# A change to a kernel

A Trainium2 kernel in raw Bass. Each change is traced through the code before it is run; then its result is given, and at the end why.

## The inputs

From the reference program:

~~~python
kernel_name = 'mk_adj_ffn_d1_adj_r2_9081e8'
_drawn_inputs = setup_inputs
def setup_inputs(seed: int=0):
    np.random.seed(seed)
    _w = jnp.asarray
    def _rec_inputs():
        import jax
        import jax.numpy as jnp
        _gk = jax.random.key(seed)
        x = -0.0002928 + 1 * jax.random.normal(jax.random.fold_in(_gk, 1), (32, 256, 128), jnp.float32)
        _a = jax.random.bernoulli(jax.random.fold_in(_gk, 2), 0.015625, (32, 256, 256))
        adj = _a.astype(jnp.int32)
        return (x, adj)
    x, adj = _rec_inputs()
    def _L0_gnn_setup():
        import jax, jax.numpy as jnp
        import numpy as np
        NEG_INF = -1000000000.0
        LEAKY_SLOPE = 0.2
        key = jax.random.key(seed)
        k1, k2, k3, k4 = jax.random.split(key, 4)
        B, N, D_in, D_out = (8, 1024, 128, 128)
        x = jax.random.normal(k1, (B, N, D_in), dtype=jnp.float32)
        adj_matrix = jax.random.randint(k2, (B, N, N), 0, 2, dtype=jnp.int32)
        W = jax.random.normal(k3, (D_out, D_in), dtype=jnp.float32) / np.sqrt(D_in)
        a = jax.random.normal(k4, (1, 2 * D_out), dtype=jnp.float32) / np.sqrt(2 * D_out)
        return {'x': x, 'adj_matrix': adj_matrix, 'W': W, 'a': a}
    _L0_gnn_all = _L0_gnn_setup()
    _L0_gnn_in = {k: v for k, v in _L0_gnn_all.items() if k in ('W', 'a')}
    del _L0_gnn_all
    def _L0_ffn_setup():
        import jax, jax.numpy as jnp
        import numpy as np
        TOP_K = 2
        key = jax.random.key(seed)
        ks = jax.random.split(key, 4)
        B, L, D, H, E = (8, 2048, 128, 512, 8)
        s = 0.02
        return {'x': jax.random.normal(ks[0], (B, L, D), jnp.float32), 'Wg': jax.random.normal(ks[1], (D, E), jnp.float32) * s, 'bg': jnp.zeros((E,), jnp.float32), 'W1': jax.random.normal(ks[2], (E, D, H), jnp.float32) * s, 'b1': jnp.zeros((E, H), jnp.float32), 'W2': jax.random.normal(ks[3], (E, H, D), jnp.float32) * s, 'b2': jnp.zeros((E, D), jnp.float32)}
    _L0_ffn_all = _L0_ffn_setup()
    _L0_ffn_in = {k: v for k, v in _L0_ffn_all.items() if k in ('Wg', 'bg', 'W1', 'b1', 'W2', 'b2')}
    del _L0_ffn_all
    return {'x': x, 'adj': adj, 'L0_gnn_W': _L0_gnn_in['W'], 'L0_gnn_a': _L0_gnn_in['a'], 'L0_ffn_Wg': _L0_ffn_in['Wg'], 'L0_ffn_bg': _L0_ffn_in['bg'], 'L0_ffn_W1': _L0_ffn_in['W1'], 'L0_ffn_b1': _L0_ffn_in['b1'], 'L0_ffn_W2': _L0_ffn_in['W2'], 'L0_ffn_b2': _L0_ffn_in['b2']}
def setup_inputs(seed=0):
    import zlib
    import numpy as np
    out = dict(_drawn_inputs(seed))
    spreads = {'L0_ffn_bg': (0.0, 0.1), 'L0_ffn_b1': (0.0, 0.548), 'L0_ffn_b2': (0.0, 0.1)}
    factors = {}
    for name, (base, spread) in spreads.items():
        noise = np.random.default_rng([zlib.crc32(name.encode()), seed]).standard_normal(out[name].shape)
        drawn = base * np.exp(spread * noise) if base else spread * noise
        out[name] = jnp.asarray(drawn.astype(out[name].dtype))
    for name, factor in factors.items():
        out[name] = (out[name] * factor).astype(out[name].dtype)
    return out
~~~

## The kernel

This version passes the check below. Parts that the changes do not touch are left out, as marked.

~~~python
from contextlib import ExitStack
import concourse.bass as bass
from concourse import mybir
F32 = mybir.dt.float32
F16 = mybir.dt.float16
BF16 = mybir.dt.bfloat16
I32 = mybir.dt.int32
U32 = mybir.dt.uint32
ALU = mybir.AluOpType
ACT = mybir.ActivationFunctionType
AX = mybir.AxisListType.X
RMAX = bass.bass_isa.ReduceOp.max
P = 128
EPS = 1e-5
SLOPE = 0.2
MASKED = -1e30
REJECT = -3e38
X_SCALE = 1024.0
FAR = 1 << 20
def graph_moe(nc, x, adj, W, a, Wg, bg, W1, b1, W2, b2, out):
    B, N, D = x.shape
    E, _, H = W1.shape
    TOK = B * N
    TT = TOK // P
    GT = N // P
    G = 4
    BT = G * GT
    Q = G // 2
    NB = B // G
    C = H // P
    T = 256
    TH = T // P
    NT = 2 * TOK // T + E
    XS = 8
    NT += -NT % XS
    SPARE = NT - 2 * TOK // T
    RS = TOK + T
    ROW = D + 1
    FC = 8
    FT = TT // FC
    YS = 4
    assert D == P and GT == 2 and C == 4
    x_v = x.rearrange("b (t p) d -> p (b t) d", p=P)
    out_v = out.rearrange("b (t p) d -> p (b t) d", p=P)
    adj_v = adj.rearrange("b (t p) j -> p (b t) j", p=P)
    rows_d = nc.dram_tensor("expert_rows", [E * RS + SPARE * T, ROW], F32).ap()
    y_d = nc.dram_tensor("expert_out", [2 * TOK, D], F32).ap()
    y_v = y_d.rearrange("(k t p) d -> p k t d", k=2, p=P)
    with ExitStack() as ctx:
        def sb(name, shape, dt=F32):
            return ctx.enter_context(nc.sbuf_tensor(name, shape, dt))
        def sem(name):
            return ctx.enter_context(nc.semaphore(name))
        bank = [ctx.enter_context(nc.psum_tensor(f"bank{i}", [P, 512], F32)) for i in range(8)]
# ... lines 55 to 58 left out
        before = sb("before", [P, P])
# ... lines 60 to 85 left out
        X = sb("X", [P, TT, D])
        adj_sb = sb("adj_sb", [P, BT, N], I32)
        S = sb("S", [P, BT, N])
# ... lines 89 to 97 left out
        h_sb = sb("h_sb", [P, G, GT, D + 1])
# ... lines 99 to 134 left out
        XL = sb("XL", [P, XS, TH, ROW])
# ... lines 136 to 158 left out
        s_ts1 = sem("s_ts1")
        s_hr = sem("s_hr")
        s_h = sem("s_h")
        s_mask = sem("s_mask")
        s_s = sem("s_s")
# ... lines 164 to 205 left out
        s_va = sem("s_va")
        s_vr = sem("s_vr")
        s_vt = sem("s_vt")
        T_BANK = bank[0]
        HB = [bank[1], bank[2]]
        PT = [bank[3], bank[4]]
        AR = [bank[5], bank[6]]
        MISC = bank[7]
        LOGITS = MISC[:, 64:64 + BT * E]
        RANK = MISC[:, 128:128 + BT * E]
        COUNT = MISC[:, 192:192 + E]
        TB = [bank[0], bank[7]]
        Z = [[bank[1], bank[2]], [bank[3], bank[4]]]
        Y = [bank[5], bank[6]]
        def experts(eng, s, n):
            return nc.values_load_multi_w_load_instructions(
                expert_of[0:1, bass.ds(s, n)], [eng.engine], min_val=0, max_val=E - 1,
                skip_runtime_bounds_check_because="the tile table is cut off at E - 1")[1]
# ... lines 224 to 226 left out
            def load_x(b):
                sp.dma_start(X[:, bass.ds(b * BT, BT), :], x_v[:, bass.ds(b * BT, BT), :]).then_inc(s_x, 16)
            def load_adj(b):
                sp.dma_start(adj_sb[:, :, :], adj_v[:, bass.ds(b * BT, BT), :]).then_inc(s_adj, 16)
# ... lines 231 to 252 left out
                             filler[:, 0:TH, :]).then_inc(s_filled, 16)
            sp.wait_ge(s_filled, 16 * (E + 1))
            sp.wait_ge(s_scat, 16 * 2 * BT * NB)
            def load(s, k, wait):
                if wait is not None:
                    sp.wait_ge(s_ysc[k % 4], wait)
                    sp.sem_inc(s_sturn, 1)
                row = sp.value_load(row_of[0:1, bass.ds(s, 1)], min_val=0, max_val=E * RS + SPARE * T - T)
                sp.dma_start(XL[:, k, :, :], rows_d[bass.ds(row, T), :].rearrange("(h p) r -> p h r", p=P)
                             ).then_inc(s_load[k], 16)
            for k in range(XS):
                load(k, k, None)
            with sp.Fori(1, NT // XS) as r:
                for k in range(XS):
                    load(r * XS + k, k, r * (XS // 4 * 16 * TH) + (k // 4 + 1 - XS // 4) * 16 * TH)
            for k in range(4):
                sp.wait_ge(s_ysc[k], 16 * TH * NT // 4)
            def load_y(q, k):
                for c in range(2):
                    sp.dma_start(yf[:, k, c, :, :], y_v[:, c, bass.ds(q * FT, FT), :]).then_inc(s_yl[k], 16)
            for k in range(YS):
                load_y(k, k)
            with sp.Fori(1, FC // YS) as r:
                for k in range(YS):
                    sp.wait_ge(s_fin, r * YS + (k + 1 - YS))
                    load_y(r * YS + k, k)
        @block.gpsimd
        def _(pool):
            pool.memset(ident[:, :], 0.0)
            pool.memset(ones[:, :], 1.0)
            pool.memset(picks_before[:, :], 0.0)
            pool.memset(filler[:, :, 0:D], 0.0)
            pool.iota(filler[:, :, D:D + 1].bitcast(U32), pattern=[[0, SPARE * TH], [0, 1]], base=FAR,
                      channel_multiplier=0).then_inc(s_const, 1)
            pool.wait_ge(s_const, 1)
            pool.affine_select(out=ident[:, :], in_=ident[:, :], compare_op=ALU.not_equal, fill=1.0, base=0,
                               pattern=[[-1, P]], channel_multiplier=1)
            pool.affine_select(out=before[:, :], in_=ones[:, :], compare_op=ALU.is_gt, fill=0.0, base=0,
                               pattern=[[1, P]], channel_multiplier=-1)
            pool.iota(ramp[:, :, :], pattern=[[0, BT], [-1, E]], base=E, channel_multiplier=0,
                      allow_small_or_imprecise_dtypes=True)
            pool.iota(region[:, :, :], pattern=[[0, BT], [RS, E]], base=0, channel_multiplier=0,
                      allow_small_or_imprecise_dtypes=True)
            pool.iota(y_row[:, :, :], pattern=[[TOK, 2], [P, TT]], base=0, channel_multiplier=1)
            pool.iota(tau[:, :], pattern=[[1, NT]], base=0, channel_multiplier=0,
                      allow_small_or_imprecise_dtypes=True).then_inc(s_const, 1)
            pool.wait_ge(s_amax, 1)
            pool.partition_all_reduce(wmax_all[:, :], wmax[:, :], P, RMAX).then_inc(s_gmax, 1)
            with pool.Fori(0, NB) as b:
                for c, ready in enumerate((s_pack, s_pack2)):
                    pool.wait_ge(ready, b + 1)
                    pool.sem_inc(s_turn, 1)
                    for t in range(BT):
                        pool.indirect_dma_start(
                            rows_d[:, :], bass.IndirectOffsetOnAxis(ap=target[:, c, t:t + 1], axis=0),
                            pack[:, c, t, :], None).then_inc(s_scat, 16)
                pool.wait_ge(s_wsc, b + 1)
                pool.sem_inc(s_turn, 1)
                for n, (full, hi, lo) in enumerate(((w1f, w1h, w1l), (w2f, w2h, w2l))):
                    at = bass.ds(b * H, H)
                    last = pool.tensor_tensor(lo[:, at], full[:, at], hi[:, at], ALU.subtract)
                last.then_inc(s_wlo, 1)
                pool.wait_ge(s_scat, b * (16 * 2 * BT) + 16 * 2 * BT)
                pool.sem_inc(s_packfree, 1)
            with pool.Fori(0, NT // XS) as r:
                for k in range(XS):
                    pool.wait_ge(s_ys, r * XS + (k + 1))
                    pool.sem_inc(s_turn, 1)
                    for half in range(TH):
                        pool.indirect_dma_start(
                            y_d[:, :],
                            bass.IndirectOffsetOnAxis(ap=XL[:, k, half, D:D + 1].bitcast(U32), axis=0),
                            y_sb[:, k % 4, half * P:(half + 1) * P], None,
                            bounds_check=2 * TOK - 1, oob_is_err=False).then_inc(s_ysc[k % 4], 16)
        @block.scalar
        def _(act):
            act.dma_start(b1_in[E * C:, :], a.rearrange("o (s p) -> (o s) p", p=P)).then_inc(s_wl, 16)
            act.dma_start(bg_rep[:, :], bg.rearrange("(o e) -> o e", o=1).broadcast_to([P, E])).then_inc(s_wl, 16)
            act.dma_start(b2_rep[:, :], b2.rearrange("(o e) d -> o (e d)", o=1).broadcast_to([P, E * D])
                          ).then_inc(s_wl, 16)
            act.wait_ge(s_const, 2)
            act.dma_start(rows_d[E * RS:E * RS + SPARE * T, :].rearrange("(h p) r -> p h r", p=P),
                          filler[:, :, :]).then_inc(s_filled, 16)
            def normalise(b, q):
                act.wait_ge(s_rstd, b + 1)
                act.sem_inc(s_aturn, 1)
                for t in range(q * 2 * GT, (q + 1) * 2 * GT):
                    last = act.activation(xn[:, t, :], X[:, bass.ds(b * BT + t, 1), :], ACT.Identity,
                                          bias=shift[:, t:t + 1], scale=rstd[:, 0, t:t + 1])
                last.then_inc(s_xn, 1)
            def turned_first(i, q):
                act.wait_ge(s_t1, i * Q + (q + 1))
                act.activation(xnT[:, 2 * q:2 * q + 2, :], T_BANK[:, :].rearrange("p (g n) -> p g n", g=2), ACT.Copy
                               ).then_inc(s_ts1, 1)
            def turned_probs(j, g):
                act.wait_ge(s_pt, j * G + (g + 1))
                act.activation(pT[:, g, :], PT[g % 2][:, :], ACT.Copy).then_inc(s_pts, 1)
            def copy_h(i, g):
                act.wait_ge(s_hr, i * G + (g + 1))
                act.activation(h_sb[:, g, :, :], HB[g % 2][:, 0:GT * (D + 1)].rearrange("p (t d) -> p t d", t=GT),
                               ACT.Copy).then_inc(s_h, 1)
            def add_left(i):
                act.wait_ge(s_negm, i + 1)
                for g in range(G):
                    for t in range(g * GT, (g + 1) * GT):
                        last = act.activation(S[:, t, :], S[:, t, :], ACT.Identity,
                                              bias=h_sb[:, g, t % GT, D:])
                    last.then_inc(s_sum, 1)
            def probs(i, g):
                act.wait_ge(s_leaky, i * G + (g + 1))
                for t in range(g * GT, (g + 1) * GT):
                    last = act.activation(S[:, t, :], S[:, t, :], ACT.Exp, bias=negm[:, t:t + 1],
                                          accum_out=psum_p[:, t:t + 1])
                last.then_inc(s_p, 1)
            def turned_second(j, q):
                act.wait_ge(s_t2, j * Q + (q + 1))
                act.activation(xn2T[:, 2 * q:2 * q + 2, :], HB[q][:, :].rearrange("p (g n) -> p g n", g=2), ACT.Copy
                               ).then_inc(s_ts2, 1)
            def second_pack(j):
                act.wait_ge(s_pack, j + 1)
                act.activation(pack[:, 1, :, 0:D], pack[:, 0, :, 0:D], ACT.Copy).then_inc(s_pack2, 1)
            def high_rows(l):
                act.wait_ge(s_packfree, l + 1)
                act.wait_ge(s_xn2, l * G + G)
                act.activation(pack[:, 0, :, 0:D // 2].bitcast(F16), xn2[:, :, :], ACT.Copy, scale=X_SCALE
                               ).then_inc(s_phi, 1)
            def high_weights(e):
                for n, (full, hi) in enumerate(((w1f, w1h), (w2f, w2h))):
                    last = act.activation(hi[:, bass.ds(e * H, H)], full[:, bass.ds(e * H, H)], ACT.Copy,
                                          scale=scale[:, n:n + 1])
                last.then_inc(s_whi, 1)
            def scaled_weights(e):
                act.wait_ge(s_whi, e + 1)
                act.sem_inc(s_aturn, 1)
                for n, full in enumerate((w1f, w2f)):
                    last = act.activation(full[:, bass.ds(e * H, H)], full[:, bass.ds(e * H, H)], ACT.Copy,
                                          scale=scale[:, n:n + 1])
                last.then_inc(s_wsc, 1)
            def batch(i, j, l, more):
                if i is not None:
                    turned_first(i, 1)
                    copy_h(i, 0)
                    copy_h(i, 1)
                if j is not None:
                    high_weights(j)
                if i is not None:
                    copy_h(i, 2)
                    copy_h(i, 3)
                if l is not None:
                    high_rows(l)
                if j is not None:
                    scaled_weights(j)
                if i is not None:
                    add_left(i)
                    for g in range(G + 1):
                        if g < G:
                            probs(i, g)
                        if g >= 1:
                            turned_probs(i, g - 1)
                if more:
                    normalise(i + 1, 0)
                if j is not None:
                    turned_second(j, 0)
                if more:
                    normalise(i + 1, 1)
                    turned_first(i + 1, 0)
                if j is not None:
                    turned_second(j, 1)
                if l is not None:
                    second_pack(l)
            normalise(0, 0)
            normalise(0, 1)
            turned_first(0, 0)
            batch(0, None, None, True)
            act.wait_ge(s_scale, 1)
            batch(1, 0, None, True)
            with act.Fori(2, NB - 1) as i:
                batch(i, i - 1, i - 2, True)
            batch(NB - 1, NB - 2, NB - 3, False)
            batch(None, NB - 1, NB - 2, False)
            high_rows(NB - 1)
            second_pack(NB - 1)
            act.activation(gap[:, :], gap[:, :], ACT.Exp).then_inc(s_egap, 1)
            act.wait_ge(s_tab, 1)
            def turned_tile(s, k):
                act.wait_ge(s_tt, s + 1)
                act.activation(xT[:, k % 2, :], TB[k % 2][:, 0:T].bitcast(F16), ACT.Copy).then_inc(s_tts, 1)
            def gelu(s, k, e, wait):
                k %= 2
                for c in range(C):
                    if c % 2 == 0:
                        act.wait_ge(s_z, s * 2 + (c // 2 + 1))
                        if wait:
                            act.wait_ge(s_split, s * 2 + (c // 2 - 3))
                        act.sem_inc(s_aturn, 1)
                    ins = act.activation(hid[:, k, c * T:(c + 1) * T], Z[k][c // 2][:, (c % 2) * T:(c % 2 + 1) * T],
                                         ACT.Gelu, bias=b1T[:, bass.ds(e * C + c, 1)], scale=inv[:, 0:1])
                    if c % 2 == 1:
                        ins.then_inc(s_g, 1)
            def tiles_of(s0, wait, last):
                es = experts(act, s0, 4)
                for k in range(4):
                    if not (last and k == 3):
                        turned_tile(s0 + (k + 1), k + 1)
                    gelu(s0 + k, k, es[k], wait or k >= 2)
            turned_tile(0, 0)
            tiles_of(0, False, False)
            with act.Fori(1, NT // 4 - 1) as r:
                tiles_of(r * 4, True, False)
            tiles_of(NT - 4, True, True)
            with act.Fori(0, FC) as q:
                act.wait_ge(s_fin, q + 1)
                act.dma_start(out_v[:, bass.ds(q * FT, FT), :], X[:, bass.ds(q * FT, FT), :]).then_inc(s_out, 16)
            act.wait_ge(s_out, 16 * FC)
        @block.tensor
        def _(pe):
            pe.wait_ge(s_const, 2)
            pe.wait_ge(s_wl, 16 * 6)
            pe.transpose(T_BANK[:, 0:D], w_in[:, :], ident[:, :])
            pe.transpose(T_BANK[:, 256:256 + E * C + 2], b1_in[:, :], ident[0:E * C + 2, 0:E * C + 2]
                         ).then_inc(s_prep_ps, 1)
            pe.wait_ge(s_prep, 1)
            pe.matmul(T_BANK[:, 128:130], w_in[:, :], b1T[:, E * C:], start=True, stop=True).then_inc(s_prep_ps, 1)
            pe.wait_ge(s_prep, 2)
            def turn_first(i, q):
                pe.wait_ge(s_xn, i * Q + (q + 1))
                if q:
                    pe.wait_ge(s_ts1, i * Q + q)
                for t in range(2 * GT):
                    last = pe.transpose(T_BANK[:, t * P:(t + 1) * P], xn[:, q * 2 * GT + t, :], ident[:, :])
                last.then_inc(s_t1, 1)
            def project(i, g, first):
                pe.wait_ge(s_ts1, i * Q + (g // 2 + 1))
                if g >= 2:
                    pe.wait_ge(s_h, i * G + (g - 1))
                for t in range(GT):
                    pe.matmul(HB[g % 2][:, t * (D + 1):(t + 1) * (D + 1)], xnT[:, g, t * P:(t + 1) * P], wT[:, :],
                              start=True, stop=True)
                if first:
                    if g >= 2:
                        pe.wait_ge(s_s, i * G + (g - 1))
                else:
                    pe.wait_ge(s_x1, (i - 1) * G + (g + 1))
                pe.matmul(AR[g % 2][:, N:2 * N], wr_rep[:, :], xnT[:, g, :], start=True, stop=True
                          ).then_inc(s_hr, 1)
            def turn_probs(j, g):
                pe.wait_ge(s_p, j * G + (g + 1))
                if g >= 2:
                    pe.wait_ge(s_pts, j * G + (g - 1))
                for n in range(GT):
                    for t in range(GT):
                        last = pe.transpose(PT[g % 2][:, n * N + t * P:n * N + (t + 1) * P],
                                            S[:, g * GT + t, n * P:(n + 1) * P], ident[:, :])
                last.then_inc(s_pt, 1)
            def attend(j, g, scores):
                pe.wait_ge(s_pts, j * G + (g + 1))
                pe.wait_ge(s_s, scores)
                for t in range(GT):
                    for n in range(GT):
                        last = pe.matmul(AR[g % 2][:, t * P:(t + 1) * P],
                                         pT[:, g, n * N + t * P:n * N + (t + 1) * P],
                                         h_sb[:, g, n, 0:D], start=(n == 0), stop=(n == GT - 1))
                last.then_inc(s_av, 1)
            def turn_second(j, q):
                pe.wait_ge(s_xn2, j * G + (2 * q + 2))
                for t in range(2 * GT):
                    last = pe.transpose(HB[q][:, t * P:(t + 1) * P], xn2[:, q * 2 * GT + t, :], ident[:, :])
                last.then_inc(s_t2, 1)
            def route(j, g):
                pe.wait_ge(s_ts2, j * Q + (g // 2 + 1))
                for t in range(GT):
                    n = (g * GT + t) * E
                    last = pe.matmul(LOGITS[:, n:n + E], xn2T[:, g, t * P:(t + 1) * P], wg[:, :], start=True, stop=True)
                if g == G - 1:
                    last.then_inc(s_lg, 1)
            def rank(j):
                pe.wait_ge(s_picks, j + 1)
                flat = picks[:, :, :].rearrange("p t e -> p (t e)")
                pe.matmul(RANK[:, :], before16[:, :], flat, start=True, stop=False)
                for t in range(1, BT):
                    pe.matmul(RANK[:, t * E:], ones16[:, :], flat[:, 0:(BT - t) * E], start=False, stop=False)
                pe.matmul(RANK[:, :].rearrange("p (t e) -> p t e", e=E), ones16[:, :],
                          picks_before16[:, :].rearrange("p (o e) -> p o e", o=1).broadcast_to([P, BT, E]),
                          start=False, stop=True).then_inc(s_rank, 1)
            def batch(i, j, l, more):
                if i is not None:
                    project(i, 0, j is None)
                    project(i, 1, j is None)
                    turn_first(i, 1)
                if j is not None:
                    for g in range(2, G):
                        if i is None:
                            pe.wait_ge(s_x1, j * G + (g - 1))
                        attend(j, g, (j + 1) * G + ((g - 1) if i is not None else 0))
                if i is not None:
                    project(i, 2, j is None)
                if l is not None:
                    rank(l)
                if i is not None:
                    project(i, 3, j is None)
                    turn_probs(i, 0)
                    turn_probs(i, 1)
                    for g in range(2):
                        attend(i, g, i * G + (g + 3))
                        turn_probs(i, g + 2)
                if j is not None:
                    for q in range(Q):
                        turn_second(j, q)
                if more:
                    turn_first(i + 1, 0)
                if j is not None:
                    for g in range(G):
                        route(j, g)
            turn_first(0, 0)
            batch(0, None, None, True)
            batch(1, 0, None, True)
            with pe.Fori(2, NB - 1) as i:
                batch(i, i - 1, i - 2, True)
            batch(NB - 1, NB - 2, NB - 3, False)
            batch(None, NB - 1, NB - 2, False)
            rank(NB - 1)
            pe.wait_ge(s_pack, NB)
            pe.matmul(COUNT, ones16[:, :], picks_before16[:, :], start=True, stop=True).then_inc(s_cnt, 1)
            pe.wait_ge(s_tab, 1)
            pe.wait_ge(s_wlo, E)
            def turn_tile(s, k, landed):
                pe.wait_ge(s_load[k], landed)
                parts = XL[:, k, :, :].bitcast(F16)
                tb = TB[k % 2][:, 0:T].bitcast(F16)
                for part in range(2):
                    for half in range(TH):
                        last = pe.transpose(tb[:, part * T + half * P:part * T + (half + 1) * P],
                                            parts[:, half, part * D:(part + 1) * D], ident16[:, :])
                last.then_inc(s_tt, 1)
            def hidden(s, k, e, wait):
                k %= 2
                pe.wait_ge(s_tts, s + 1)
                for c in range(C):
                    if wait and c % 2 == 0:
                        pe.wait_ge(s_g, s * 2 + (c // 2 - 3))
                    z = Z[k][c // 2][:, (c % 2) * T:(c % 2 + 1) * T]
                    hi = w1h[:, bass.ds(e * H + c * P, P)]
                    lo = w1l[:, bass.ds(e * H + c * P, P)]
                    pe.matmul(z, hi, xT[:, k, 0:T], start=True, stop=False)
                    pe.matmul(z, hi, xT[:, k, T:2 * T], start=False, stop=False)
                    last = pe.matmul(z, lo, xT[:, k, 0:T], start=False, stop=True)
                    if c % 2 == 1:
                        last.then_inc(s_z, 1)
            def output(u, k, e, wait):
                k %= 2
                pe.wait_ge(s_split, u * 2 + 2)
                if wait:
                    pe.wait_ge(s_ys, u - 1)
                for half in range(TH):
                    y = Y[k][:, half * P:(half + 1) * P]
                    for c in range(C):
                        at = slice(c * T + half * P, c * T + (half + 1) * P)
                        hi = w2h[:, bass.ds(e * H + c * P, P)]
                        lo = w2l[:, bass.ds(e * H + c * P, P)]
                        pe.matmul(y, hh[:, k, at], hi, start=(c == 0), stop=False)
                        pe.matmul(y, hh[:, k, at], lo, start=False, stop=False)
                        last = pe.matmul(y, hl[:, k, at], hi, start=False, stop=(c == C - 1))
                last.then_inc(s_y, 1)
            turn_tile(0, 0, 16)
            es = experts(pe, 0, XS)
            for s in range(XS):
                if s >= 2:
                    output(s - 2, s - 2, es[s - 2], s >= 4)
                turn_tile(s + 1, (s + 1) % XS, 16 * ((s + 1) // XS + 1))
                hidden(s, s, es[s], s >= 2)
            def tiles_of(r, s0, last):
                for k in range(XS):
                    if k % 4 == 0:
                        es = experts(pe, s0 + k - 2, 6)
                    output(s0 + (k - 2), k, es[k % 4], True)
                    if not (last and k == XS - 1):
                        turn_tile(s0 + (k + 1), (k + 1) % XS, r * 16 + 16 * ((k + 1) // XS + 1))
                    hidden(s0 + k, k, es[k % 4 + 2], True)
            with pe.Fori(1, NT // XS - 1) as r:
                tiles_of(r, r * XS, False)
            tiles_of(NT // XS - 1, NT - XS, True)
            es = experts(pe, NT - 2, 2)
            for k in range(2):
                output(NT - 2 + k, k, es[k], True)
        @block.vector
        def _(dve):
            count = [0]
            def link(ins, sem_, base=0):
                count[0] += 1
                ins.then_inc(sem_, 1)
                dve.wait_ge(sem_, base + count[0])
            dve.sem_inc(s_packfree, 1)
            dve.wait_ge(s_const, 2)
            dve.tensor_copy(ident16[:, :], ident[:, :])
            dve.tensor_copy(ones16[:, :], ones[:, :])
            dve.tensor_copy(before16[:, :], before[:, :])
            dve.memset(picks_before16[:, :], 0.0)
            dve.wait_ge(s_prep_ps, 1)
            dve.tensor_copy(wT[:, 0:D], T_BANK[:, 0:D])
            dve.tensor_copy(b1T[:, :], T_BANK[:, 256:256 + E * C + 2]).then_inc(s_prep, 1)
            dve.wait_ge(s_prep_ps, 2)
            dve.tensor_copy(wT[:, D:], T_BANK[:, 128:129])
            link(dve.tensor_copy(wr[:, :], T_BANK[:, 129:130]), s_v)
            dve.tensor_scalar(wr_rep[:, :], ones[:, :], wr[:, :], None, ALU.mult).then_inc(s_prep, 1)
            class Own:
                def __init__(self, sem_, each):
                    self.sem, self.each = sem_, each
                def begin(self, start):
                    self.start, self.n = start, 0
                def __call__(self, ins):
                    self.n += 1
                    ins.then_inc(self.sem, 1)
                    dve.wait_ge(self.sem, self.start + self.n)
                def end(self):
                    assert self.n == self.each, self.n
            NORM, ATT, ROUT = 15, 2, 17
            norm, att, rout = Own(s_vn, NORM), Own(s_va, ATT), Own(s_vr, ROUT)
            def statistics(which, b):
                for t in range(BT):
                    last = dve.bn_stats(stats[:, which, t, :], X[:, bass.ds(b * BT + t, 1), :])
                return last
            def factors(which, last):
                norm(last)
                dve.sem_inc(s_vturn, 1)
                for w in which:
                    for t in range(BT):
                        last = dve.bn_aggr(mv[:, w, t, :], stats[:, w, t, :])
                norm(last)
                at = slice(which[0], which[-1] + 1)
                var, r, n = mv[:, at, :, 1], rstd[:, at, :], newton[:, at, :]
                norm(dve.tensor_scalar(var, var, EPS, float(1 << 26), ALU.add, ALU.mult))
                norm(dve.tensor_scalar(r.bitcast(I32), var.bitcast(I32), 1, None, ALU.logical_shift_right))
                norm(dve.tensor_scalar(r.bitcast(I32), r.bitcast(I32), -1.0, float(0x5F3759DF), ALU.mult, ALU.add))
                for grown in (1.0, 2.0, 16.0):
                    norm(dve.tensor_tensor(n, r, var, ALU.mult))
                    norm(dve.tensor_tensor(n, n, r, ALU.mult))
                    norm(dve.scalar_tensor_tensor(r, n, 3.0 * grown * grown, r, ALU.subtract, ALU.mult,
                                                  reverse0=True))
                if 0 in which:
                    norm(dve.scalar_tensor_tensor(shift[:, :], mv[:, 0, :, 0], -1.0, rstd[:, 0, :],
                                                  ALU.mult, ALU.mult))
                    dve.sem_inc(s_rstd, 1)
            def mask(i, j, g):
                if g == 0:
                    dve.wait_ge(s_adj, i * 16 + 16)
                if j is not None:
                    dve.wait_ge(s_pt, j * G + (g + 1))
                at = slice(g * GT, (g + 1) * GT)
                dve.tensor_scalar(S[:, at, :], adj_sb[:, at, :], 0.0, MASKED, ALU.is_equal, ALU.mult
                                  ).then_inc(s_mask, 1)
            def right_scores(i, g):
                dve.wait_ge(s_mask, i * G + (g + 1))
                dve.wait_ge(s_h, i * G + (g + 1))
                dve.sem_inc(s_vturn, 1)
                for t in range(g * GT, (g + 1) * GT):
                    last = dve.tensor_tensor_reduce(S[:, t, :], S[:, t, :], AR[g % 2][:, N:2 * N], 1.0, -3e38,
                                                    ALU.add, ALU.max, rmax[:, t:t + 1])
                last.then_inc(s_s, 1)
            def row_maxima(i):
                left = h_sb[:, :, :, D].rearrange("p g t -> p (g t)")
                dve.wait_ge(s_s, i * G + G)
                att(dve.scalar_tensor_tensor(nsum[:, :], rmax[:, :], -1.0, left, ALU.mult, ALU.subtract))
                dve.scalar_tensor_tensor(negm[:, :], nsum[:, :], SLOPE, nsum[:, :], ALU.mult, ALU.min
                                         ).then_inc(s_negm, 1)
            def leaky(i, g):
                dve.wait_ge(s_sum, i * G + (g + 1))
                both = S[:, g * GT:(g + 1) * GT, :]
                dve.scalar_tensor_tensor(both, both, SLOPE, both, ALU.mult, ALU.max).then_inc(s_leaky, 1)
            def residual(j, g):
                dve.wait_ge(s_av, j * G + (g + 1))
                for t in range(g * GT, (g + 1) * GT):
                    xt = X[:, bass.ds(j * BT + t, 1), :].rearrange("p o d -> p (o d)")
                    last = dve.scalar_tensor_tensor(xt, AR[g % 2][:, (t % GT) * P:(t % GT + 1) * P],
                                                    rsum[:, t:t + 1], xt, ALU.mult, ALU.add)
                last.then_inc(s_x1, 1)
            def second_norm(j):
                for t in range(BT):
                    last = dve.tensor_scalar(xn2[:, t, :], X[:, bass.ds(j * BT + t, 1), :], mv[:, 1, t, 0:1],
                                             rstd[:, 1, t:t + 1], ALU.subtract, ALU.mult)
                    if t % GT == GT - 1:
                        last.then_inc(s_xn2, 1)
            def over_e(v):
                return v[:, :].rearrange("p (t o) -> p t o", o=1).broadcast_to([P, BT, E])
            def choose(oh, m, f):
                rout(dve.tensor_reduce(m[:, :], lg[:, :, :], AX, ALU.max))
                rout(dve.tensor_tensor(tmp[:, :, :], lg[:, :, :], over_e(m), ALU.is_equal))
                rout(dve.tensor_tensor(tmp[:, :, :], tmp[:, :, :], ramp[:, :, :], ALU.mult))
                rout(dve.tensor_reduce(f[:, :], tmp[:, :, :], AX, ALU.max))
                rout(dve.tensor_tensor(oh[:, :, :], ramp[:, :, :], over_e(f), ALU.is_equal))
            def first_choice(l):
                dve.wait_ge(s_lg, l + 1)
                rout(dve.tensor_tensor(lg[:, :, :], LOGITS.rearrange("p (t e) -> p t e", e=E),
                                       bg_rep[:, :].rearrange("p (o e) -> p o e", o=1).broadcast_to([P, BT, E]),
                                       ALU.add))
                choose(oh1, m1, f1)
            def second_choice(l):
                rout(dve.scalar_tensor_tensor(lg[:, :, :], oh1[:, :, :], REJECT, lg[:, :, :], ALU.mult, ALU.add))
                choose(oh2, m2, f2)
                dve.tensor_tensor(picks[:, :, :], oh1[:, :, :], oh2[:, :, :], ALU.add).then_inc(s_picks, 1)
                dve.tensor_tensor(gap[:, bass.ds(l * BT, BT)], m2[:, :], m1[:, :], ALU.subtract)
            def picks_total(l):
                dve.wait_ge(s_picks, l + 1)
                rout(dve.tensor_reduce(picks_sum[:, :], picks[:, :, :].rearrange("p t e -> p e t"), AX, ALU.add))
                rout(dve.tensor_tensor(picks_before[:, :], picks_before[:, :], picks_sum[:, :], ALU.add))
            def destinations(l):
                dve.wait_ge(s_rank, l + 1)
                dve.tensor_copy(picks_before16[:, :], picks_before[:, :])
                rout(dve.tensor_tensor(slot[:, :, :], RANK.rearrange("p (t e) -> p t e", e=E), region[:, :, :],
                                       ALU.add))
                dve.tensor_tensor(oh1[:, :, :], oh1[:, :, :], slot[:, :, :], ALU.mult)
                rout(dve.tensor_tensor(oh2[:, :, :], oh2[:, :, :], slot[:, :, :], ALU.mult))
                dve.tensor_reduce(target_f[:, 0, :], oh1[:, :, :], AX, ALU.add)
                rout(dve.tensor_reduce(target_f[:, 1, :], oh2[:, :, :], AX, ALU.add))
            def rows(l):
                hi = pack[:, 0, :, 0:D // 2].bitcast(F16)
                lo = pack[:, 0, :, D // 2:D].bitcast(F16)
                dve.wait_ge(s_phi, l + 1)
                dve.wait_ge(s_packfree, l + 1)
                dve.scalar_tensor_tensor(lo, xn2[:, :, :], X_SCALE, hi, ALU.mult, ALU.subtract)
                dve.tensor_copy(pack[:, :, :, D].bitcast(U32), y_row[:, :, bass.ds(l * BT, BT)])
                dve.tensor_copy(target[:, :, :], target_f[:, :, :]).then_inc(s_pack, 1)
            def batch(i, j, l, more):
                if l is not None:
                    rout.begin(l * ROUT)
                if more:
                    dve.wait_ge(s_x, i * 16 + 32)
                    dve.sem_inc(s_vturn, 1)
                    last = statistics(0, i + 1)
                if i is not None:
                    for g in range(G):
                        mask(i, j, g)
                if j is not None:
                    dve.wait_ge(s_p, j * G + G)
                    att(dve.reciprocal(rsum[:, :], psum_p[:, :]))
                    residual(j, 0)
                    residual(j, 1)
                if l is not None:
                    first_choice(l)
                if i is not None:
                    right_scores(i, 0)
                    right_scores(i, 1)
                if l is not None:
                    second_choice(l)
                if j is not None:
                    residual(j, 2)
                    residual(j, 3)
                if l is not None:
                    picks_total(l)
                if i is not None:
                    right_scores(i, 2)
                    right_scores(i, 3)
                if l is not None:
                    destinations(l)
                if i is not None:
                    row_maxima(i)
                if l is not None:
                    rows(l)
                if j is not None:
                    dve.wait_ge(s_x1, j * G + G)
                    dve.sem_inc(s_vturn, 1)
                    last = statistics(1, j)
                if i is not None:
                    for g in range(G):
                        leaky(i, g)
                if more:
                    dve.wait_ge(s_xn, i * Q + Q)
                factors(([0] if more else []) + ([1] if j is not None else []), last)
                if j is not None:
                    second_norm(j)
            norm.begin(0)
            dve.wait_ge(s_x, 16)
            factors([0], statistics(0, 0))
            norm.begin(NORM), att.begin(0)
            batch(0, None, None, True)
            dve.wait_ge(s_ew, 32)
            dve.tensor_reduce(wmax[:, 0:1], w1f[:, :], AX, ALU.max, apply_absolute_value=True)
            dve.tensor_reduce(wmax[:, 1:2], w2f[:, :], AX, ALU.max, apply_absolute_value=True)
            link(dve.tensor_reduce(wmax[:, 2:3], b1T[:, 0:E * C], AX, ALU.max, apply_absolute_value=True), s_v)
            dve.tensor_copy(wmax[:, 3:4], wmax[:, 2:3]).then_inc(s_amax, 1)
            dve.wait_ge(s_gmax, 1)
            link(dve.scalar_tensor_tensor(wmax_all[:, 2:3], wmax_all[:, 0:1], float(D), wmax_all[:, 2:3],
                                          ALU.mult, ALU.add), s_v)
            link(dve.tensor_scalar(wmax_all[:, :], wmax_all[:, :], 1e-12, None, ALU.max), s_v)
            link(dve.tensor_scalar(pow2[:, :], wmax_all[:, :].bitcast(I32), 0x7F800000, None, ALU.bitwise_and), s_v)
            link(dve.tensor_scalar(scale[:, :].bitcast(I32), pow2[:, :], -1.0, float((254 + 13) << 23),
                                   ALU.mult, ALU.add), s_v)
            link(dve.tensor_scalar(inv[:, :].bitcast(I32), scale[:, :].bitcast(I32), -1.0, float(254 << 23),
                                   ALU.mult, ALU.add), s_v)
            dve.tensor_tensor(inv[:, 1:2], inv[:, 1:2], inv[:, 2:3], ALU.mult)
            dve.tensor_scalar(inv[:, 0:1], inv[:, 0:1], 1.0 / X_SCALE, None, ALU.mult).then_inc(s_scale, 1)
            norm.begin(2 * NORM), att.begin(ATT - 1)
            batch(1, 0, None, True)
            with dve.Fori(2, NB - 1) as i:
                norm.begin(i * NORM + NORM), att.begin(i * ATT - 1)
                batch(i, i - 1, i - 2, True)
                norm.end(), att.end(), rout.end()
            norm.begin(NB * NORM), att.begin(NB * ATT - ATT - 1)
            batch(NB - 1, NB - 2, NB - 3, False)
            norm.begin(NB * NORM + NORM - 1), att.begin(NB * ATT - 1)
            batch(None, NB - 1, NB - 2, False)
            rout.begin((NB - 1) * ROUT)
            first_choice(NB - 1)
# ... lines 855 to 859 left out
            def lt(ins):
                link(ins, s_vt)
# ... lines 862 to 887 left out
            def split(s, k):
                k %= 2
                for half in range(2):
                    at = slice(half * 2 * T, (half + 1) * 2 * T)
                    dve.wait_ge(s_g, s * 2 + (half + 1))
                    dve.tensor_scalar(hh[:, k, at], hid[:, k, at], scale[:, 2:3], None, ALU.mult).then_inc(s_hi, 1)
                    dve.wait_ge(s_hi, s * 2 + (half + 1))
                    dve.scalar_tensor_tensor(hl[:, k, at], hid[:, k, at], scale[:, 2:3], hh[:, k, at],
                                             ALU.mult, ALU.subtract).then_inc(s_split, 1)
            def outputs(u, k, e, scattered):
                dve.wait_ge(s_y, u + 1)
                if scattered is not None:
                    dve.wait_ge(s_ysc[k], scattered)
                both = [v.rearrange("p (h d) -> p h d", d=D) for v in (y_sb[:, k, :], Y[k % 2][:, 0:T])]
                bias = b2_rep[:, bass.ds(e * D, D)].rearrange("p (o d) -> p o d", o=1).broadcast_to([P, TH, D])
                dve.scalar_tensor_tensor(both[0], both[1], inv[:, 1:2], bias, ALU.mult, ALU.add).then_inc(s_ys, 1)
# ... lines 904 to 908 left out
            def tiles_of(s0, before_):
                es = experts(dve, s0 - 2, 4)
                for k in range(4):
                    slot_ = (k + 2) % 4
                    outputs(s0 + (k - 2), slot_, es[k],
                            None if before_ is None else before_[0] if slot_ < 2 else before_[1])
                    split(s0 + k, k)
# ... lines 916 to 925 left out
            def finish(q, k, loaded):
                dve.wait_ge(s_yl[k], loaded)
                for c, done_ in enumerate((s_fin0, s_fin)):
                    if c:
                        dve.wait_ge(s_fin0, q + 1)
                    for t in range(FT):
                        xt = X[:, bass.ds(q * FT + t, 1), :].rearrange("p o d -> p (o d)")
                        last = dve.scalar_tensor_tensor(xt, yf[:, k, c, t, :], wts[:, c, bass.ds(q * FT + t, 1)], xt,
                                                        ALU.mult, ALU.add)
                    last.then_inc(done_, 1)
# ... lines 936 to 938 left out
_INS = ["x", "adj", "L0_gnn_W", "L0_gnn_a", "L0_ffn_Wg", "L0_ffn_bg", "L0_ffn_W1", "L0_ffn_b1", "L0_ffn_W2",
        "L0_ffn_b2"]
def kernel(**inputs):
# ... lines 942 to 947 left out
    for name in _INS:
        v = _np.ascontiguousarray(inputs[name])
        arrays[f"in_{name}_dram"] = v
        args.append(nc.dram_tensor(f"in_{name}_dram", v.shape, _mybir.dt.from_np(v.dtype), kind="ExternalInput").ap())
    shape = inputs["x"].shape
    args.append(nc.dram_tensor("out_0_dram", shape, _mybir.dt.float32, kind="ExternalOutput").ap())
# ... lines 954 to 957 left out
~~~

## The check

Each version is built for the chip and then run in the instruction-level simulator with its race detector on. The run must end, and the outputs must be finite and agree with the reference within bounds. A version can fail by a data race, a semaphore race, a deadlock, NaN or inf, wrong values, a read of memory that it has not written, or a refusal by the build. The simulator fills memory that was never written with NaN and refuses most reads of bytes that still belong to an earlier tile.

## Change 1, to the kernel above

~~~diff
--- before.py
+++ after.py
@@ -390,9 +390,9 @@
                 last.then_inc(s_wsc, 1)
             def batch(i, j, l, more):
                 if i is not None:
-                    turned_first(i, 1)
                     copy_h(i, 0)
                     copy_h(i, 1)
+                    turned_first(i, 1)
                 if j is not None:
                     high_weights(j)
                 if i is not None:
@@ -407,10 +407,12 @@
                     for g in range(G + 1):
                         if g < G:
                             probs(i, g)
-                        if g >= 1:
+                        if g >= 1 and g < G:
                             turned_probs(i, g - 1)
                 if more:
                     normalise(i + 1, 0)
+                if i is not None:
+                    turned_probs(i, 3)
                 if j is not None:
                     turned_second(j, 0)
                 if more:
@@ -702,7 +704,7 @@
                                   ).then_inc(s_mask, 1)
             def right_scores(i, g):
                 dve.wait_ge(s_mask, i * G + (g + 1))
-                dve.wait_ge(s_h, i * G + (g + 1))
+                dve.wait_ge(s_hr, i * G + (g + 1))
                 dve.sem_inc(s_vturn, 1)
                 for t in range(g * GT, (g + 1) * GT):
                     last = dve.tensor_tensor_reduce(S[:, t, :], S[:, t, :], AR[g % 2][:, N:2 * N], 1.0, -3e38,
@@ -711,6 +713,7 @@
             def row_maxima(i):
                 left = h_sb[:, :, :, D].rearrange("p g t -> p (g t)")
                 dve.wait_ge(s_s, i * G + G)
+                dve.wait_ge(s_h, i * G + G)
                 att(dve.scalar_tensor_tensor(nsum[:, :], rmax[:, :], -1.0, left, ALU.mult, ALU.subtract))
                 dve.scalar_tensor_tensor(negm[:, :], nsum[:, :], SLOPE, nsum[:, :], ALU.mult, ALU.min
                                          ).then_inc(s_negm, 1)
~~~

### Trace

1. The diff, hunk by hunk.
 - ACT `batch`: `turned_first(i, 1)` moves behind `copy_h(i, 0)` and `copy_h(i, 1)`. It touches T_BANK, xnT[2:4], HB[0..1], h_sb[0..1], s_t1, s_ts1, s_hr, s_h.
 - ACT `batch`: `turned_probs(i, 3)` moves behind `normalise(i + 1, 0)`. It touches PT[1], pT[3], s_pt, s_pts, xn, s_rstd.
 - DVE `right_scores`: the wait changes from s_h to s_hr. It touches AR[g%2], S, rmax.
 - DVE `row_maxima`: gains `dve.wait_ge(s_h, i * G + G)`. It touches h_sb column D.

2. Can the first move make PE and ACT wait on each other? PE issues `project(i, 0)`, `project(i, 1)`, `turn_first(i, 1)`. Both projections need `s_ts1 >= i*2+1`, which `turned_first(i, 0)` gave in the previous ACT batch. For i=0 it comes from the prologue. Their other wait is `s_x1 >= (i-1)*4+1` and +2, from residual(j, 0) and residual(j, 1). DVE runs these before `right_scores(i, 0)`, on s_av from attend(j, 0) and attend(j, 1) of PE's previous batch. So s_hr reaches i*4+2 without ACT's new first instructions. `turn_first(i, 1)` then needs `s_xn >= i*2+2`, from ACT's previous batch. No cycle.

3. Overwrites in this move. copy_h(i, 0) writes h_sb[0], last read by attend(i-1, 0); s_hr at i*4+1 follows s_x1, which follows that s_av. T_BANK is next written by `turn_first(i + 1, 0)`, which has no s_ts1 wait of its own; PE passed `project(i, 2)`, waiting `s_ts1 >= i*2+2`, earlier. HB[0] is rewritten by `project(i, 2)` after `s_h >= i*4+1`. These are closed.

4. `turned_probs`: the loop now gives g=1,2,3, hence turned_probs 0,1,2; the new line gives 3. Total s_pts per batch stays 4, in the same order. With `more` False the line follows directly; with i None it is skipped.

5. Does `normalise(i+1, 0)` wait on anything that needs s_pts=i*4+4? It waits `s_rstd >= i+2`, from DVE `factors` in batch i. DVE needs s_sum from add_left, s_x1, s_phi, and `s_xn >= i*2+2`, all signalled earlier. On PE, turn_probs(i, 3) needs only `s_pts >= i*4+2`. The first wait on i*4+4 is attend(i, 3) in the next batch. Trip i=0: s_rstd must reach 2; factors([0]) delivers it after leaky(0, 3), whose s_sum precedes ACT's probs. No cycle.

6. PT[1] stays occupied longer, and pT[3] is filled later. PT[1] is next written by turn_probs(i+1, 1); PE has passed attend(i, 3) with `s_pts >= i*4+4` by then. pT[3] was last read by attend(i-1, 3), which PE issued before turn_probs(i, 3), so s_pt covers it. normalise(i+1, 0) overwrites xn[0:4], read by turn_first(i, 0); ACT waited on that s_t1 in turned_first(i, 0).

7. `right_scores` on s_hr: the increment sits on the AR matmul, the last of project. PSUM's rule in the Trainium skill forbids two engines in one bank and quadrant at once, so PE's next write to AR[g%2] matters. attend(j, 2) waits `s_s >= i*4+1`; attend(j, 3) waits i*4+2. In batch 0, project(0, 2) waits `s_s >= 1`. For g=2,3, attend(i, 0) waits i*4+3 and attend(i, 1) i*4+4. ACT meanwhile reads HB, another bank.

8. What did the dropped s_h wait cover? row_maxima reads h_sb for all four groups; its new wait is i*4+4, four copies per batch: 4 at i=0, 8 at i=1, 32 at i=7. add_left's read of h_sb follows s_negm, hence this wait. Could PE overwrite HB before copy_h(i, 2) and copy_h(i, 3)? `turn_second(j, q)` waits s_xn2, and second_norm comes after row_maxima on DVE. `project(i+1, 0)` waits s_x1 from residual(i, 0), also later. Both hold.

9. Can the new wait hang? DVE reaches it after right_scores(i, 3), so project(i, 3) is done. ACT's copy_h(i, 3) is preceded by copies, turned_first(i, 1) and high_weights, none needing s_negm or s_pack of this batch. project(i, 3) needs `s_h >= i*4+2`, given early. ACT's later `high_rows` does not stand before it. The ATT count stays 2, as a wait adds nothing.

10. S, negm and rmax: S was freed by mask's s_pt wait; negm's old readers are ordered by s_p through that same wait. No new operands appear. SP lines 231 to 252 are left out; nothing printed ties them to s_h.

11. No fault is found. The riskiest access is HB reuse without the early s_h wait, closed by `dve.wait_ge(s_h, i * G + G)` ahead of second_norm and the next residual. The forecast is that the version passes.

Verdict before the run: it passes the check (chance of passing: 93 in 100).

### Result

The version passed the check.

## Why change 1 passed

A near version failed with a data race:

~~~text
RaceCondition: Single-core race (core 0)
READ(h_sb) without proper synchronization with prior op WRITE(h_sb) which is Activation instruction #17, but this READ is only synchronized with Activation instructions through #16.
Prior Instruction I-773 : ACT Activation wait:S[s_hr]>=3 out=[dt.float32@h_sb_set+516:[[1032, 128], [1, 258]]] in=[dt.float32@bank1_set:[[512, 128], [1, 258]], 0, 1, 0] func=ActivationFunctionType.Copy  update:S[s_h]++1
[cut]
~~~

From that version to this one:

~~~diff
--- before.py
+++ after.py
@@ -714,4 +714,5 @@
                 left = h_sb[:, :, :, D].rearrange("p g t -> p (g t)")
                 dve.wait_ge(s_s, i * G + G)
+                dve.wait_ge(s_h, i * G + G)
                 att(dve.scalar_tensor_tensor(nsum[:, :], rmax[:, :], -1.0, left, ALU.mult, ALU.subtract))
                 dve.scalar_tensor_tensor(negm[:, :], nsum[:, :], SLOPE, nsum[:, :], ALU.mult, ALU.min
~~~

The weakest place is `row_maxima`, where DVE reads column D of all four `h_sb` groups as `left`. In the passing kernel, `right_scores` waited on `s_h` for each group, so the following `s_s` wait carried the copies with it. Change 1 waits there on `s_hr` instead, which signals PE's matmuls, not ACT's copy.

Without a further wait, DVE learns of ACT's copies only through PE. `project(0, 3)` waits `s_h >= 2` and `s_ts1 >= 2`, which covers copy_h(0, 0), copy_h(0, 1) and turned_first(0, 1), but neither copy_h(0, 2) nor copy_h(0, 3).

The near version's message matches. The unsynchronised write waits `s_hr>=3` and lands at `h_sb_set+516`; 516 is 2 × 258, so it is copy_h(0, 2). DVE was ordered only through ACT instruction #16, likely turned_first(0, 1), the instruction just before it in this batch. The message is cut before the reader; it is likely the `left` operand.

The sole differing line, `dve.wait_ge(s_h, i * G + G)`, asks for all four copies of batch i. The rule, from the message and the code, is that the reading engine must be synchronized through the write itself, here by a wait reaching the write's own increment. The wait cannot hang: copy_h(i, 3) needs nothing that `row_maxima` gives.

On a chip. No chip run of this version is shown, and a pass in the simulator leaves that open.

The trace in hindsight. Step 8 decided it: it asked what the dropped `s_h` wait covered and found the new count of i*4+4, which is 4, 8 and 32 for i = 0, 1 and 7. Step 9 rightly showed that the wait can be met.

Step 11 ranks "HB reuse" as the riskiest access, but the near version broke first on `h_sb`. HB also has a second guard: `second_norm` follows `leaky`, whose `s_sum` comes from ACT after copy_h(i, 3).

Step 8 does not mention PE's read of `h_sb` in `attend`. That closes through `s_pts`, which follows `probs`, `s_leaky`, `s_sum`, `s_negm` and so the new wait. The pass settles the deadlock doubts of steps 2, 5 and 9 for the simulator. No step rested on left-out lines.

To carry over. When a consumer's wait is moved back from a copy's semaphore to the producer's, list every later read on that engine that relied on the old wait for the copied buffer, and check that each still has a wait covering all the copies it reads.
